# A change to a kernel

A Trainium2 kernel in Tile for eight cores. Each change is traced through the code before it is run; then its result is given, and at the end why.

## The inputs

From the reference program:

~~~python
kernel_name = 'mk_metaformer_d1_conv_nchw2048_r4_c02cf1'
_drawn_inputs = setup_float32
def setup_float32(seed: int=0):
    np.random.seed(seed)
    _w = jnp.asarray
    def _rec_inputs():
        import jax
        import jax.numpy as jnp
        _gk = jax.random.key(0)
        x = -0.0002221 + 1 * jax.random.normal(jax.random.fold_in(_gk, 1), (16, 512, 24, 8), jnp.float32)
        return x
    x = _rec_inputs()
    def _L0_conv_setup():
        import jax, jax.numpy as jnp
        from jax import lax
        import numpy as np
        B, C, H, W = (16, 512, 24, 8)
        CR = C // 8
        key = jax.random.key(0)
        k1, k2, k3, k4 = jax.random.split(key, 4)
        x = jax.random.normal(k1, (B, C, H, W), dtype=jnp.float32)
        fc1_w = jax.random.normal(k2, (CR, C), dtype=jnp.float32) * (1.0 / np.sqrt(C))
        fc2_w = jax.random.normal(k3, (C, CR), dtype=jnp.float32) * (1.0 / np.sqrt(CR))
        sa_w = jax.random.normal(k4, (1, 2, 7, 7), dtype=jnp.float32) * 0.1
        return {'x': x, 'fc1_w': fc1_w, 'fc2_w': fc2_w, 'sa_w': sa_w}
    _L0_conv_all = _L0_conv_setup()
    _L0_conv_in = {k: v for k, v in _L0_conv_all.items() if k in ('fc1_w', 'fc2_w', 'sa_w')}
    del _L0_conv_all
    def _L0_ffn_setup():
        import jax, jax.numpy as jnp
        import numpy as np
        EPS = 1e-05
        def _bitlinear(x, w):
            rms = jax.lax.rsqrt(jnp.maximum(jnp.mean(w * w), EPS))
            w_quant = jnp.clip(jnp.round(w * rms), -1.0, 1.0) / rms
            w_quant = jax.lax.stop_gradient(w_quant - w) + w
            scale = 127.0 / jnp.maximum(jnp.max(jnp.abs(x), axis=-1, keepdims=True), EPS)
            x_quant = jnp.clip(jnp.round(x * scale), -128.0, 127.0) / scale
            x_quant = jax.lax.stop_gradient(x_quant - x) + x
            return jnp.einsum('bsd,fd->bsf', x_quant, w_quant)
        key = jax.random.key(0)
        k1, k2, k3 = jax.random.split(key, 3)
        n_embd, d_ff = (512, 2048)
        B, S = (4, 512)
        x = jax.random.normal(k1, (B, S, n_embd), dtype=jnp.float32)
        w1 = jax.random.normal(k2, (d_ff, n_embd), dtype=jnp.float32) * 0.02
        w2 = jax.random.normal(k3, (n_embd, d_ff), dtype=jnp.float32) * 0.02
        return {'x': x, 'w1': w1, 'w2': w2}
    _L0_ffn_all = _L0_ffn_setup()
    _L0_ffn_in = {k: v for k, v in _L0_ffn_all.items() if k in ('w1', 'w2')}
    del _L0_ffn_all
    return {'x': x, 'L0_conv_fc1_w': _L0_conv_in['fc1_w'], 'L0_conv_fc2_w': _L0_conv_in['fc2_w'], 'L0_conv_sa_w': _L0_conv_in['sa_w'], 'L0_ffn_w1': _L0_ffn_in['w1'], 'L0_ffn_w2': _L0_ffn_in['w2']}
def setup_float32(seed=0):
    import zlib
    import numpy as np
    out = dict(_drawn_inputs(seed))
    spreads = {}
    factors = {}
    for name, (base, spread) in spreads.items():
        noise = np.random.default_rng([zlib.crc32(name.encode()), seed]).standard_normal(out[name].shape)
        drawn = base * np.exp(spread * noise) if base else spread * noise
        out[name] = jnp.asarray(drawn.astype(out[name].dtype))
    for name, factor in factors.items():
        out[name] = (out[name] * factor).astype(out[name].dtype)
    return out
def setup_inputs():
    return {k: jnp.asarray(v).astype(jnp.bfloat16) for k, v in setup_float32(0).items()}
~~~

## The kernel

This version passes the check below.

~~~python
import concourse.bass as bass
from concourse import mybir
from concourse.libnrt import (
    PhysicalAddress,
    get_dma_mask_from_physical,
    logical_to_physical_core_id,
)
from concourse.masks import make_identity
F32 = mybir.dt.float32
BF = mybir.dt.bfloat16
FP16 = mybir.dt.float16
ALU = mybir.AluOpType
ACT = mybir.ActivationFunctionType
AX = mybir.AxisListType
MAGIC = 1536.0
MESH = ("core_a", "core_b", "hbm")
PIECES = {0: [(0, 0, 128), (1, 0, 64)], 1: [(1, 64, 128), (2, 0, 128)]}
def input_shard_spec():
    return {
        "x": (MESH, None, None, None),
        "L0_ffn_w1": (MESH, None),
        "L0_ffn_w2": (None, MESH),
    }
def kernel(tc, ins, outs):
    nc = tc.nc
    x, fc1, fc2, saw = ins["x"], ins["L0_conv_fc1_w"], ins["L0_conv_fc2_w"], ins["L0_conv_sa_w"]
    w1, w2 = ins["L0_ffn_w1"], ins["L0_ffn_w2"]
    out = outs[0]
    V, S, T, G, SY = nc.vector, nc.scalar, nc.tensor, nc.gpsimd, nc.sync
    ET = mybir.EngineType
    with (
        tc.sbuf_pool(name="const", bufs=1) as cp,
        tc.tile_pool(name="dram", bufs=1, space=bass.MemoryType.DRAM) as dp,
        tc.psum_pool(name="ps", bufs=1) as pp,
    ):
        def psA(shape, dt, name):
            return pp.tile(shape, dt, tag="A", bufs=4, name=name)
        def psT(shape, dt, name):
            return pp.tile(shape, dt, tag="T", bufs=2, name=name)
        def psM(shape, dt, name):
            return pp.tile(shape, dt, tag="M", bufs=2, name=name)
        def sb(shape, dt, name):
            return cp.tile(shape, dt, name=name, tag=name, bufs=1)
        sumall = [sb([1, 8, 2], F32, f"sumall{k}") for k in range(2)]
        w1all = [sb([128, 8, 4, 128], BF, f"w1all{i}") for i in range(2)]
        w2all = sb([128, 8, 2, 512], BF, "w2all")
        gath = [[sb([128, 4, 384], BF, f"gath{k}{d}") for d in range(2)] for k in range(4)]
        xs = sb([128, 2, 4, 192], BF, "xs")
        xv = x.rearrange("b (p j) h w -> p b j (h w)", j=4)
        w1r = sb([128, 2, 512], BF, "w1r")
        w2r = sb([128, 4, 256], BF, "w2r")
        fc1r = sb([64, 512], BF, "fc1r")
        fc2r = sb([128, 4, 64], BF, "fc2r")
        pad = sb([94, 15], BF, "pad")
        V.memset(pad[:], 0.0)
        for ch in range(2):
            (SY if ch else S).dma_start(out=pad[ch * 47 + 20:ch * 47 + 27, 4:11], in_=saw[0, ch])
        SY.dma_start(out=xs[:, 0], in_=xv[:, 0])
        SY.dma_start(out=xs[:, 1], in_=xv[:, 1])
        SY.dma_start(out=w1r[:], in_=w1.rearrange("(i p) c -> p i c", i=2))
        SY.dma_start(out=fc1r[:], in_=fc1[:, :])
        SY.dma_start(out=fc2r[:], in_=fc2.rearrange("(p j) r -> p j r", j=4))
        cc_cm = tc.collective(
            replica_groups=[list(range(8))],
            shared_outs=[*[t[:] for t in sumall], *[t[:] for t in w1all], w2all[:], *[g[:] for p in gath for g in p]], sems=13)
        cc = cc_cm.__enter__()
        ms_cm = tc.manual_schedule(engines={ET.PE, ET.DVE, ET.Activation, ET.Pool})
        ms_cm.__enter__()
        warm = sb([128, 1], F32, "warm")
        V.memset(warm[:], 0.0)
        S.activation(warm[:], warm[:], ACT.Gelu)
        idb = sb([128, 128], BF, "idb")
        make_identity(nc, idb[:])
        ones = sb([128, 128], F32, "ones")
        V.memset(ones[:], 1.0)
        nhalf = sb([128, 1], F32, "nhalf")
        V.memset(nhalf[:], -0.5)
        eps2 = sb([128, 1], F32, "eps2")
        V.memset(eps2[:], 1e-5)
        phalf = sb([128, 1], F32, "phalf")
        V.memset(phalf[:], 0.5)
        idh = sb([128, 128], FP16, "idh")
        make_identity(nc, idh[:])
        rev = sb([96, 96], BF, "rev")
        G.memset(rev[:], 0.0)
        G.affine_select(out=rev[:], in_=rev[:], compare_op=ALU.not_equal, fill=1.0,
                        base=-95, pattern=[[1, 96]], channel_multiplier=1)
        sel = sb([128, 3, 2], BF, "sel")
        V.memset(sel[:], 0.0)
        V.memset(sel[:, 0, 0:1], 1.0)
        V.memset(sel[0:64, 1, 0:1], 1.0)
        V.memset(sel[64:128, 1, 1:2], 1.0)
        V.memset(sel[:, 2, 1:2], 1.0)
        NP = 47 * 15
        pd = dp.tile([94, 15], BF, name="pd")
        S.dma_start(out=pd[:], in_=pad[:])
        S.dma_start(out=w2r[:], in_=w2.rearrange("(p j) f -> p j f", j=4))
        traw = []
        for hf in range(2):
            t = sb([96, 2, 360], BF, f"thalf{hf}")
            for ch in range(2):
                src = pd[0:1, 0:1]
                src = bass.AP(tensor=src.tensor, offset=src.offset + ch * NP + hf * 12 * 15,
                              ap=[[15, 12], [1, 8], [1, 353]])
                SY.dma_start(out=t[:, ch, 0:353], in_=src)
            traw.append(t)
        xt = [sb([128, 512], BF, f"xt{c}") for c in range(3)]
        xn = [sb([128, 512], BF, f"xn{c}") for c in range(3)]
        px, stt, mv, rs1 = {}, {}, {}, {}
        pT = [pp.tile([128, 2, 384], BF, tag="A", bufs=4, name=f"xnT{h}") for h in range(2)]
        def x_transposes(c, psl, v):
            if c not in px:
                px[c] = (psA if c == 2 else psT)([128, 512], BF, "xp")
            for j in range(4):
                T.transpose(px[c][psl, j * 128:(j + 1) * 128], v[:, j, :], idb[:])
        def ln1_bn(c):
            st = stt[c] = sb([128, 6], F32, f"st{c}")
            V.bn_stats(st[:], px[c][:])
            if c < 2:
                S.copy(xt[c][:], px[c][:])
        def ln1_stats(c, mid=None):
            st = stt[c]
            m = mv[c] = sb([128, 2], F32, f"mv{c}")
            V.bn_aggr(m[:], st[:])
            if mid:
                mid()
            V.tensor_scalar(out=m[:, 1:2], in0=m[:, 1:2], scalar1=1e-6, scalar2=None, op0=ALU.add)
            rs1[c] = sb([128, 1], F32, f"rs{c}")
            G.tensor_tensor(out=rs1[c][:], in0=m[:, 1:2], in1=nhalf[:], op=ALU.pow)
        def ln1_apply(c):
            V.tensor_scalar(out=xn[c][:], in0=(px if c == 2 else xt)[c][:], scalar1=mv[c][:, 0:1], scalar2=rs1[c][:],
                            op0=ALU.subtract, op1=ALU.mult)
        def ln1_transposes(c):
            for j in range(4):
                T.transpose(pT[j // 2][:, j % 2, c * 128:(c + 1) * 128], xn[c][:, j * 128:(j + 1) * 128], idb[:])
        ssum = sb([128, 2], F32, "ssum")
        mysum = sb([1, 2, 2], F32, "mysum")
        def sumsq(k, w):
            junk = sb([128, 1024], BF, f"sqw{k}")
            S.activation(junk[:], w, ACT.Square, accum_out=ssum[:, k:k + 1])
        def send_sum(k):
            pm = psM([1, 2], F32, "pm_sum")
            for n in range(2):
                T.matmul(pm[:, n:n + 1], lhsT=ones[:, 0:1], rhs=ssum[:, k:k + 1], start=True, stop=True)
            return pm
        def send_sum2(k, pm):
            (S.copy if k else V.tensor_copy)(mysum[:, k, :], pm[:])
            inc = cc.remote_dma_broadcast_einops(sumall[k][:], mysum[:, k, :], remote_sem=cc.sems[k],
                                                 repeat="R p f -> S p R f")
            cc.wait_inc(cc.sems[k], inc, acquire=[sumall[k][:]])
        th = [sb([128, 1], F32, f"th{k}") for k in range(2)]
        th2 = [sb([128, 1], F32, f"th2{k}") for k in range(2)]
        def threshold(k):
            pm = psM([128, 16], F32, "pm_bc")
            T.matmul(pm[:], lhsT=ones[0:1, :], rhs=sumall[k][:].rearrange("o r k -> o (r k)"), start=True, stop=True)
            return pm
        ggs = [sb([128, 1], F32, f"gg{k}") for k in range(2)]
        def threshold2(k, pm, step):
            gg = ggs[k]
            if step == 0:
                V.tensor_reduce(gg[:], pm[:], axis=AX.X, op=ALU.add)
                return
            V.tensor_scalar(out=gg[:], in0=gg[:], scalar1=0.125 / (2048 * 512), scalar2=0.25e-5, op0=ALU.mult, op1=ALU.max)
            G.tensor_tensor(out=th[k][:], in0=gg[:], in1=phalf[:], op=ALU.pow)
        def rms_scale(k):
            G.tensor_scalar(out=th2[k][:], in0=th[k][:], scalar1=2.0 if k else 2.0 / 512.0, scalar2=0.0, op0=ALU.mult, op1=ALU.add)
        def ternary(k, wt, allt, sem, name, E, mid=None, fill=lambda n: None):
            sh = [128, 4, wt.shape[-1]] if k == 0 else list(wt.shape)
            pos = sb(sh, BF, f"wpos{name}")
            neg = sb(sh, BF, f"wneg{name}")
            q = sb(sh, BF, f"wq{name}")
            fill(0)
            E.tensor_scalar(out=pos[:], in0=wt, scalar1=th[k][:], scalar2=None, op0=ALU.is_gt)
            fill(1)
            E.tensor_scalar(out=neg[:], in0=wt, scalar1=-1.0, scalar2=th[k][:], op0=ALU.mult, op1=ALU.is_gt)
            fill(2)
            if mid:
                mid()
            E.tensor_tensor(out=q[:], in0=pos[:], in1=neg[:], op=ALU.subtract)
            fl = allt[:].rearrange("p r a b -> p r (a b)")
            inc = cc.remote_dma_broadcast_einops(fl, q[:].rearrange("p a b -> p (a b)"),
                                                 remote_sem=sem, repeat="R p f -> S p R f")
            cc.wait_inc(sem, inc, acquire=[allt[:]])
        thalf = []
        def conv_compact():
            for hf in range(2):
                tcmp = sb([96, 2, 24, 8], BF, f"tcmp{hf}")
                G.tensor_copy(tcmp[:], traw[hf][:].rearrange("p c (h w) -> p c h w", w=15)[:, :, :, 0:8])
                thalf.append(tcmp[:].rearrange("p c h w -> p c (h w)"))
        tz = {}
        TZ = {"A": (0, 0, 0, 128, 0), "B": (0, 0, 128, 64, 0), "C": (1, 64, 0, 64, 64), "D": (1, 0, 64, 128, 64)}
        for name in "ABCD":
            tz[name] = sb([128, 2, 256], BF, f"tz{name}")
            V.memset(tz[name][:, :, 192 * (1 - TZ[name][0]):192 * (1 - TZ[name][0]) + 64], 0.0)
        def toeplitz(name):
            b, prow, t0, nt, c0 = TZ[name]
            pt = psT([128, 2, 192], BF, "tzp")
            for ch in range(2):
                for hf in range(2):
                    T.matmul(
                        pt[prow:prow + nt, ch, 96 * (1 - hf):96 * (1 - hf) + 96],
                        lhsT=thalf[hf][:, ch, t0:t0 + nt], rhs=rev[:], is_transpose=True)
            S.copy(tz[name][prow:prow + nt, :, c0:c0 + 192], pt[prow:prow + nt, :, :])
        x1 = [sb([128, 512], BF, f"x1_{c}") for c in range(3)]
        xsum = [sb([128, 1], F32, f"xsum{c}") for c in range(3)]
        yy = [sb([128, 512], BF, f"yy_{c}") for c in range(3)]
        xnT = sb([128, 4, 384], BF, "xnT")
        pool = [sb([128, 4, 2], BF, f"pool{b}") for b in range(2)]
        hs = [sb([64, 1], BF, f"hs{b}") for b in range(2)]
        tca = [sb([128, 512], BF, f"tca{b}") for b in range(2)]
        cak2 = [sb([128, 4], BF, f"cak2{b}") for b in range(2)]
        ssb = [sb([128, 2, 2], BF, f"ssb{b}") for b in range(2)]
        tg = [sb([128, 2], F32, f"tg{b}") for b in range(2)]
        pca = {}
        def at_avg(b):
            pv = psM([128, 4], F32, "pm_avg")
            cs = [c for c, _, _ in PIECES[b]]
            for j in range(4):
                for n, c in enumerate(cs):
                    T.matmul(pv[:, j:j + 1], lhsT=xn[c][:, j * 128:(j + 1) * 128], rhs=sel[:, c, b:b + 1],
                             start=(n == 0), stop=(n == len(cs) - 1))
            S.mul(pool[b][:, :, 0], pv[:], 1.0 / 192.0)
        def at_xnT(b):
            bs = slice(b * 192, (b + 1) * 192)
            for h in range(2):
                S.copy(xnT[:, 2 * h:2 * h + 2, bs], pT[h][:, :, bs])
        fold = sb([128, 4, 168], BF, "fold")
        def at_max_fold(b, step):
            o = b * 192
            if step == 0:
                V.tensor_tensor(out=fold[:, :, 0:96], in0=xnT[:, :, o:o + 96], in1=xnT[:, :, o + 96:o + 192], op=ALU.max)
            elif step == 1:
                V.tensor_tensor(out=fold[:, :, 96:144], in0=fold[:, :, 0:48], in1=fold[:, :, 48:96], op=ALU.max)
            elif step == 2:
                V.tensor_tensor(out=fold[:, :, 144:168], in0=fold[:, :, 96:120], in1=fold[:, :, 120:144], op=ALU.max)
            else:
                V.tensor_reduce(pool[b][:, :, 1], fold[:, :, 144:168], axis=AX.X, op=ALU.max)
        def at_max(b, h):
            bs = slice(b * 192, (b + 1) * 192)
            V.tensor_reduce(pool[b][:, 2 * h:2 * h + 2, 1], pT[h][:, :, bs], axis=AX.X, op=ALU.max)
        def at_fc1(b):
            ph = psM([64, 2], F32, "pm_h")
            for j in range(4):
                T.matmul(ph[:], lhsT=fc1T[:, j, :], rhs=pool[b][:, j, :], start=(j == 0), stop=(j == 3))
            return ph
        def at_relu(b, ph):
            hr = sb([64, 2], F32, f"hr{b}")
            V.tensor_scalar(out=hr[:], in0=ph[:], scalar1=0.0, scalar2=0.0, op0=ALU.max, op1=ALU.add, accum_out=hs[b][:])
        def at_fc2(b):
            pc = pca[b] = psA([128, 512], F32, "pca")
            T.matmul(pc[:], lhsT=hs[b][:].to_broadcast([64, 128]), rhs=fc2T[:], start=True, stop=True)
            pk = psM([128, 4], F32, "pm_col")
            for j in range(4):
                T.matmul(pk[:, j:j + 1], lhsT=fc2T[:, j * 128:(j + 1) * 128], rhs=hs[b][:], start=True, stop=True)
            S.activation(tca[b][:], pc[:], ACT.Tanh, scale=0.5)
            cak = sb([128, 4], F32, f"cak{b}")
            S.activation(cak[:], pk[:], ACT.Tanh, scale=0.5)
            return cak
        def at_gain(b, cak):
            V.tensor_scalar(out=tca[b][:], in0=tca[b][:], scalar1=1.0, scalar2=None, op0=ALU.add)
            V.tensor_scalar(out=cak2[b][:], in0=cak[:], scalar1=0.5 / 512, scalar2=0.5 / 512, op0=ALU.mult, op1=ALU.add)
        def at_mean(b):
            psv = psM([128, 2], F32, "pm_sv")
            if b == 0:
                cols = [(0, 0, 128), (1, 128, 192)]
            else:
                cols = [(0, 128, 256), (1, 256, 384)]
            for n, k0, k1_ in cols:
                for j in range(4):
                    T.matmul(psv[0:k1_ - k0, n:n + 1], lhsT=xnT[:, j, k0:k1_], rhs=cak2[b][:, j:j + 1], start=(j == 0), stop=(j == 3))
            for n, k0, k1_ in cols:
                S.copy(ssb[b][0:k1_ - k0, 0, n:n + 1], psv[0:k1_ - k0, n:n + 1])
        def at_y(b):
            for n, (c, p0, p1) in enumerate(PIECES[b]):
                V.tensor_tensor_reduce(out=yy[c][p0:p1, :], in0=tca[b][p0:p1, :], in1=xn[c][p0:p1, :], scale=0.5,
                                       scalar=-3.0e38, op0=ALU.mult, op1=ALU.max,
                                       accum_out=ssb[b][p0:p1, 1, n:n + 1])
        def at_conv(b, n):
            pg = psM([128, 1], F32, "pm_g")
            k = 0
            for ch in range(2):
                for pn, (tn, (c, p0, p1)) in enumerate(zip("AB" if b == 0 else "CD", PIECES[b])):
                    T.matmul(pg[:], lhsT=tz[tn][p0:p1, ch, n * 128:(n + 1) * 128],
                             rhs=ssb[b][p0:p1, ch, pn:pn + 1], start=(k == 0), stop=(k == 3))
                    k += 1
            S.activation(tg[b][:, n:n + 1], pg[:], ACT.Tanh, scale=0.5)
        def at_gate(b, n):
            V.tensor_scalar(out=tg[b][:, n:n + 1], in0=tg[b][:, n:n + 1], scalar1=0.5, scalar2=0.5, op0=ALU.mult, op1=ALU.add)
        def at_out(b, n):
            c, p0, p1 = PIECES[b][n]
            V.scalar_tensor_tensor(out=x1[c][p0:p1, :], in0=yy[c][p0:p1, :], scalar=tg[b][p0:p1, n:n + 1],
                                   in1=xt[c][p0:p1, :], op0=ALU.mult, op1=ALU.add, accum_out=xsum[c][p0:p1, :])
        w1v = [w[:].rearrange("p r j f -> p j r f") for w in w1all]
        q1T = [sb([128, 4, 128], BF, f"q1T{c}") for c in range(3)]
        q2T = [sb([128, 16, 128], BF, f"q2T{c}") for c in range(3)]
        k1 = [sb([128, 1], F32, f"k1{c}") for c in range(3)]
        hm = [sb([128, 8], F32, f"hm{c}") for c in range(3)]
        hmj = [sb([128, 4], F32, f"hmj{c}") for c in range(3)]
        k1a = [sb([128, 1], F32, f"k1a{c}") for c in range(3)]
        hh = [sb([128, 2048], BF, f"h{c}") for c in range(3)]
        def norm2(c, fill=lambda n: None):
            xc = sb([128, 512], BF, f"xc{c}")
            fill(0)
            V.tensor_scalar(out=xc[:], in0=x1[c][:], scalar1=512.0, scalar2=xsum[c][:], op0=ALU.mult, op1=ALU.subtract)
            fill(1)
            am = sb([128, 4], F32, f"am{c}")
            V.tensor_reduce(am[:, 0:1], xc[:], axis=AX.X, op=ALU.max, apply_absolute_value=True)
            fill(2)
            V.tensor_scalar(out=am[:, 1:2], in0=am[:, 0:1], scalar1=512.0 * 1e-5 * (1e-5 ** 0.5), scalar2=1.0 / 127.0,
                            op0=ALU.max, op1=ALU.mult)
            fill(3)
            V.reciprocal(am[:, 2:3], am[:, 1:2])
            q1 = sb([128, 512], FP16, f"q1{c}")
            V.tensor_scalar(out=q1[:], in0=xc[:], scalar1=am[:, 2:3], scalar2=MAGIC, op0=ALU.mult, op1=ALU.add)
            return q1, am, xc
        vsum = [sb([128, 2], F32, f"vs{c}") for c in range(3)]
        def norm2_sq(c, xc):
            sqc = sb([128, 512], BF, f"sqc{c}")
            S.activation(sqc[:], xc[:], ACT.Square, scale=1.0 / 512.0, accum_out=vsum[c][:, 0:1])
            S.activation(vsum[c][:, 1:2], vsum[c][:, 0:1], ACT.Identity, scale=1.0 / 512.0, bias=eps2[:])
        def norm2_rs(c, am):
            vs = vsum[c]
            G.tensor_tensor(out=k1a[c][:], in0=am[:, 1:2], in1=th2[0][:], op=ALU.mult)
            rs = sb([128, 1], F32, f"rs2{c}")
            G.tensor_tensor(out=rs[:], in0=vs[:, 1:2], in1=nhalf[:], op=ALU.pow)
            return rs
        def fc1_transposes():
            pt = psT([128, 4, 64], BF, "fc1p")
            for j in range(4):
                T.transpose(pt[:, j, :], fc1r[:, j:512:4], idb[0:64, 0:64])
            S.copy(fc1T[:], pt[:])
        def fc2_transposes():
            pt = psT([64, 512], BF, "fc2p")
            for j in range(4):
                T.transpose(pt[:, j * 128:(j + 1) * 128], fc2r[:, j, :], idb[:])
            S.copy(fc2T[:], pt[:])
        fc1T = sb([128, 4, 64], BF, "fc1T")
        fc2T = sb([64, 512], BF, "fc2T")
        w1t = sb([128, 4, 256], BF, "w1t")
        w2t = sb([128, 2, 512], BF, "w2t")
        def w1_transposes():
            pt = psT([128, 4, 256], BF, "w1p")
            for j in range(4):
                for i in range(2):
                    T.transpose(pt[:, j, i * 128:(i + 1) * 128], w1r[:, i, j:512:4], idb[:])
            S.copy(w1t[:], pt[:])
        def w2_transposes():
            pt = psA([128, 2, 512], BF, "w2p")
            for j in range(4):
                for i in range(2):
                    T.transpose(pt[:, i, j * 128:(j + 1) * 128], w2r[:, j, i * 128:(i + 1) * 128], idb[:])
            return pt
        def q1_transposes(c, q1):
            for h in range(2):
                pq = psT([128, 2, 128], FP16, "q1p")
                for j in range(2):
                    jj = 2 * h + j
                    T.transpose(pq[:, j, :], q1[:, jj * 128:(jj + 1) * 128], idh[:])
                S.activation(q1T[c][:, 2 * h:2 * h + 2, :], pq[:], ACT.Copy, bias=-MAGIC)
        def k1_scale(c, am, rs):
            G.tensor_tensor(out=k1[c][:], in0=k1a[c][:], in1=rs[:], op=ALU.mult)
        def mm1_group(c, n, mid=None):
            pa = psA([128, 512], F32, "pa")
            for j in range(4):
                T.matmul(pa[:], lhsT=q1T[c][:, j, :], rhs=w1v[n // 2][:, j, 4 * (n % 2):4 * (n % 2) + 4, :], start=(j == 0), stop=(j == 3))
                if mid and j in mid:
                    mid[j]()
            S.activation(hh[c][:, n * 512:(n + 1) * 512], pa[:], ACT.Gelu, scale=k1[c][:])
        def hmax(c, n):
            V.tensor_reduce(hm[c][:, n:n + 1], hh[c][:, n * 512:(n + 1) * 512], axis=AX.X, op=ALU.max, apply_absolute_value=True)
        q2 = [sb([128, 2048], FP16, f"q2{c}") for c in range(3)]
        def quant2(c):
            m = hm[c]
            V.tensor_scalar(out=hmj[c][:], in0=m[:, 0:4], scalar1=1.0 / 127.0, scalar2=1e-5 / 127.0,
                            op0=ALU.mult, op1=ALU.max, accum_out=m[:, 5:6])
            V.reciprocal(m[:, 6:7], m[:, 5:6])
            for hf in range(2):
                hs_ = slice(hf * 1024, (hf + 1) * 1024)
                V.tensor_scalar(out=q2[c][:, hs_], in0=hh[c][:, hs_], scalar1=m[:, 6:7], scalar2=MAGIC, op0=ALU.mult, op1=ALU.add)
            G.tensor_tensor(out=m[:, 7:8], in0=m[:, 5:6], in1=th2[1][:], op=ALU.mult)
        def q2_transposes(c, hf, eng):
            pq = psT([128, 8, 128], FP16, "q2p")
            for k in range(8):
                T.transpose(pq[:, k, :], q2[c][:, (hf * 8 + k) * 128:(hf * 8 + k + 1) * 128], idh[:])
            dst = q2T[c][:, hf * 8:hf * 8 + 8, :]
            if eng is S:
                S.activation(dst, pq[:], ACT.Copy, bias=-MAGIC)
            else:
                V.tensor_scalar(out=dst, in0=pq[:], scalar1=-MAGIC, scalar2=None, op0=ALU.add)
        oT = {(b, hf): sb([128, 2, 192], BF, f"oT{b}{hf}") for b in range(2) for hf in range(2)}
        oo = [sb([128, 512], BF, f"o{c}") for c in range(3)]
        ov = out.rearrange("(r b) (p j) h w -> b p r (j h w)", b=2, j=4)
        def send(b, hf):
            k = 2 * b + hf
            sems = cc.sems[5 + 2 * k:7 + 2 * k]
            src = oT[b, hf][:].rearrange("p j t -> p (j t)")
            dst = ov[b][:, :, hf * 384:(hf + 1) * 384]
            for arm in tc.SwitchCoreId([ET.Pool, ET.SP], n=256):
                node = arm.node_id_4
                rank = arm.logical % 8
                home = arm.logical - rank
                phys = [logical_to_physical_core_id(home + r, node, trn_type="TRN2") for r in range(8)]
                masks = [get_dma_mask_from_physical(p, phys[0]) for p in phys]
                if rank == 0:
                    cc.wait_entry_barrier(synchronizes=[g[:] for g in gath[k]])
                    SY.dma_start(out=dst[:, 0, :], in_=src)
                    for d, first in ((0, 1), (1, 0)):
                        total = sum(bin(m).count("1") for m in masks[4 * d + first:4 * d + 4])
                        cc.wait_inc(sems[d], total, acquire=[gath[k][d][:]])
                        SY.dma_start(out=dst[:, 4 * d + first:4 * d + 4, :], in_=gath[k][d][:, first:4, :])
                else:
                    pa = PhysicalAddress.from_phys(phys[0], node_id=node)
                    cc.remote_dma(gath[k][rank // 4][:, rank % 4, :], src, remote_sem=sems[rank // 4], pid=pa.pnc,
                                  routing_id=pa.rid, dma_engine_mask=masks[rank])
        def mm2(c, cs_, mid=None):
            po = psA([128, cs_.stop - cs_.start], F32, "po")
            for k in range(16):
                n, rr = k // 4, k % 4
                T.matmul(po[:], lhsT=q2T[c][:, k, :], rhs=w2all[:, 4 * (n % 2) + rr, n // 2, cs_], start=(k == 0), stop=(k == 15))
                if mid and k in mid:
                    mid[k]()
            V.scalar_tensor_tensor(out=oo[c][:, cs_], in0=po[:], scalar=hm[c][:, 7:8], in1=x1[c][:, cs_], op0=ALU.mult, op1=ALU.add)
        def out_half(c, hf):
            pq = psT([128, 2, 128], BF, "op")
            for j in range(2):
                jj = 2 * hf + j
                T.transpose(pq[:, j, :], oo[c][:, jj * 128:(jj + 1) * 128], idb[:])
            if c == 0:
                S.copy(oT[0, hf][:, :, 0:128], pq[:])
            elif c == 1:
                S.copy(oT[0, hf][:, :, 128:192], pq[:, :, 0:64])
                S.copy(oT[1, hf][:, :, 0:64], pq[:, :, 64:128])
            else:
                S.copy(oT[1, hf][:, :, 64:192], pq[:])
        H0, H1, FULL = slice(0, 256), slice(256, 512), slice(0, 512)
        x_transposes(0, slice(0, 128), xs[:, 0, :, 0:128])
        x_transposes(1, slice(0, 64), xs[:, 0, :, 128:192])
        ln1_bn(0)
        ln1_stats(0)
        x_transposes(1, slice(64, 128), xs[:, 1, :, 0:64])
        x_transposes(2, slice(0, 128), xs[:, 1, :, 64:192])
        sumsq(0, w1r[:].rearrange("p i c -> p (i c)"))
        ln1_bn(1)
        ln1_stats(1)
        ln1_apply(0)
        w1_transposes()
        pm = send_sum(0)
        send_sum2(0, pm)
        ln1_apply(1)
        ln1_transposes(0)
        fc1_transposes()
        sumsq(1, w2r[:].rearrange("p i c -> p (i c)"))
        ln1_transposes(1)
        ln1_bn(2)
        at_max(0, 0)
        ln1_stats(2, lambda: at_max(0, 1))
        at_avg(0)
        fc2_transposes()
        pm = threshold(0)
        ph = at_fc1(0)
        threshold2(0, pm, 0)
        threshold2(0, pm, 1)
        at_relu(0, ph)
        pm1 = send_sum(1)
        at_xnT(0)
        conv_compact()
        send_sum2(1, pm1)
        cak = at_fc2(0)
        ln1_apply(2)
        ln1_transposes(2)
        at_xnT(1)
        toeplitz("A")
        toeplitz("B")
        at_avg(1)
        ternary(0, w1t[:, :, 0:128], w1all[0], cc.sems[2], "1a", V)
        at_gain(0, cak)
        at_mean(0)
        at_y(0)
        rms_scale(0)
        at_conv(0, 0)
        at_conv(0, 1)
        pend = {}
        toeplitz("C")
        toeplitz("D")
        def gate0():
            at_max_fold(1, 3)
            at_gate(0, 0)
            at_out(0, 0)
            pend["ph"] = at_fc1(1)
            pend["t"] = threshold(1)
            at_relu(1, pend["ph"])
        ternary(0, w1t[:, :, 128:256], w1all[1], cc.sems[3], "1b", V, gate0, lambda n: at_max_fold(1, n))
        cak = at_fc2(1)
        pt = w2_transposes()
        def fill0(n):
            if n == 1:
                threshold2(1, pend["t"], 0)
            elif n == 2:
                threshold2(1, pend["t"], 1)
                rms_scale(1)
        n2 = norm2(0, fill0)
        norm2_sq(0, n2[2])
        rs = norm2_rs(0, n2[1])
        k1_scale(0, n2[1], rs)
        at_gate(0, 1)
        at_gain(1, cak)
        busy = psM([128, 512], F32, "busy")
        T.matmul(busy[:], lhsT=idb[:], rhs=xn[0][:], start=True, stop=True)
        q1_transposes(0, n2[0])
        at_mean(1)
        S.copy(w2t[:, 0], pt[:, 0])
        at_y(1)
        T.matmul(busy[:], lhsT=idb[:], rhs=xn[0][:], start=True, stop=True)
        at_out(0, 1)
        mm1_group(0, 0, {1: lambda: at_conv(1, 0), 3: lambda: at_conv(1, 1)})
        S.copy(xt[2][:], px[2][:])
        S.copy(w2t[:, 1], pt[:, 1])
        def fill1(n):
            if n == 3:
                at_gate(1, 1)
        at_gate(1, 0)
        at_out(1, 0)
        n2 = norm2(1, fill1)
        ternary(1, w2t[:], w2all, cc.sems[4], "2", V)
        mm1_group(0, 1)
        norm2_sq(1, n2[2])
        rs = norm2_rs(1, n2[1])
        k1_scale(1, n2[1], rs)
        mm1_group(0, 2)
        at_out(1, 1)
        q1_transposes(1, n2[0])
        mm1_group(0, 3)
        n2 = norm2(2)
        mm1_group(1, 0)
        norm2_sq(2, n2[2])
        rs = norm2_rs(2, n2[1])
        k1_scale(2, n2[1], rs)
        q1_transposes(2, n2[0])
        mm1_group(1, 1)
        hmax(0, 0)
        hmax(0, 1)
        hmax(0, 2)
        hmax(0, 3)
        quant2(0)
        mm1_group(1, 2)
        mm1_group(1, 3)
        hmax(1, 0)
        hmax(1, 1)
        mm1_group(2, 0)
        hmax(1, 2)
        mm1_group(2, 1)
        hmax(1, 3)
        quant2(1)
        mm1_group(2, 2)
        q2_transposes(0, 0, S)
        hmax(2, 0)
        mm1_group(2, 3)
        q2_transposes(0, 1, S)
        hmax(2, 1)
        hmax(2, 2)
        hmax(2, 3)
        quant2(2)
        mm2(0, FULL, {3: lambda: q2_transposes(1, 0, S), 8: lambda: q2_transposes(1, 1, S)})
        mm2(1, H0, {1: lambda: q2_transposes(2, 0, S), 5: lambda: out_half(0, 0), 12: lambda: q2_transposes(2, 1, S)})
        mm2(1, H1, {4: lambda: out_half(0, 1), 9: lambda: (out_half(1, 0), send(0, 0))})
        mm2(2, H0, {6: lambda: (out_half(1, 1), send(0, 1))})
        mm2(2, H1, {6: lambda: (out_half(2, 0), send(1, 0))})
        out_half(2, 1)
        send(1, 1)
        ms_cm.__exit__(None, None, None)
        cc_cm.__exit__(None, None, None)
~~~

## The check

Each version is built for the chip and then run in the instruction-level simulator with its race detector on. The run must end, and the outputs must be finite and agree with the reference within bounds. A version can fail by a data race, a semaphore race, a deadlock, NaN or inf, wrong values, a read of memory that it has not written, or a refusal by the build. The simulator fills memory that was never written with NaN and refuses most reads of bytes that still belong to an earlier tile. Tile gives a tile its slot at its first write; tiles of one tag take their slots in the order in which the code first writes them, while other ready work may be reordered; a deadlock over slots is found when the kernel is built.

## Change 1, to the kernel above

~~~diff
--- before.py
+++ after.py
@@ -506,37 +506,37 @@
         at_gain(1, cak)
         busy = psM([128, 512], F32, "busy")
         T.matmul(busy[:], lhsT=idb[:], rhs=xn[0][:], start=True, stop=True)
+        T.matmul(busy[:, 0:64], lhsT=idb[:], rhs=xn[0][:, 0:64], start=True, stop=True)
         q1_transposes(0, n2[0])
         at_mean(1)
         S.copy(w2t[:, 0], pt[:, 0])
         at_y(1)
-        T.matmul(busy[:], lhsT=idb[:], rhs=xn[0][:], start=True, stop=True)
+        T.matmul(busy[:, 0:320], lhsT=idb[:], rhs=xn[0][:, 0:320], start=True, stop=True)
         at_out(0, 1)
-        mm1_group(0, 0, {1: lambda: at_conv(1, 0), 3: lambda: at_conv(1, 1)})
+        S.copy(w2t[:, 1], pt[:, 1])
         S.copy(xt[2][:], px[2][:])
-        S.copy(w2t[:, 1], pt[:, 1])
+        mm1_group(0, 0, {0: lambda: at_conv(1, 0)})
         def fill1(n):
             if n == 3:
                 at_gate(1, 1)
         at_gate(1, 0)
         at_out(1, 0)
         n2 = norm2(1, fill1)
-        ternary(1, w2t[:], w2all, cc.sems[4], "2", V)
-        mm1_group(0, 1)
         norm2_sq(1, n2[2])
         rs = norm2_rs(1, n2[1])
         k1_scale(1, n2[1], rs)
-        mm1_group(0, 2)
+        mm1_group(0, 1, {0: lambda: at_conv(1, 1)})
+        ternary(1, w2t[:], w2all, cc.sems[4], "2", V)
         at_out(1, 1)
-        q1_transposes(1, n2[0])
+        mm1_group(0, 2, {3: lambda: q1_transposes(1, n2[0])})
         mm1_group(0, 3)
         n2 = norm2(2)
         mm1_group(1, 0)
+        mm1_group(1, 1)
+        q1_transposes(2, n2[0])
         norm2_sq(2, n2[2])
         rs = norm2_rs(2, n2[1])
         k1_scale(2, n2[1], rs)
-        q1_transposes(2, n2[0])
-        mm1_group(1, 1)
         hmax(0, 0)
         hmax(0, 1)
         hmax(0, 2)
~~~

### Trace

1. The diff, hunk by hunk.
 - It adds a matmul into `busy[:, 0:64]` (tag M, PSUM) and narrows the later one to `busy[:, 0:320]`.
 - `S.copy(w2t[:, 1], pt[:, 1])` and `S.copy(xt[2][:], px[2][:])` now precede `mm1_group(0, 0, ...)`.
 - `mm1_group(0, 0)` keeps only `at_conv(1, 0)`, at j=0. `at_conv(1, 1)` moves to `mm1_group(0, 1, {0: ...})`.
 - `norm2_sq/norm2_rs/k1_scale` for piece 1 come before `mm1_group(0, 1)`, and `ternary(1, ..., "2", V)` (`cc.sems[4]`) comes after it.
 - `q1_transposes(1, ...)` moves into `mm1_group(0, 2)` at j=3.
 - `mm1_group(1, 1)` and `q1_transposes(2, ...)` now precede the `norm2_sq` group of piece 2.

2. Are the busy matmuls legal? `busy` is [128, 512] F32, one 2 KiB bank. Columns 0:64 and 0:320 lie inside it, and `xn[0][:, 0:64]` and `[:, 0:320]` were written by `ln1_apply(0)`. Each has `start=True, stop=True`, and nothing reads the result. The Trainium skill's PSUM page says such a start clears only the written-bits of that bank, and no other group is open in it. This closes.

3. Tag M has two slots. First writes now run: `busy`, `psv` of `at_mean(1)`, `pg` of `at_conv(1,0)`, `pg` of `at_conv(1,1)`. `busy` is last written before `mm1_group(0, 0)`, so the first `pg` can take its slot after PE is done. The second `pg` can take the slot of `psv`, whose readers are the `S.copy` calls into `ssb[1]`; these come earlier on Activation. No cycle appears.

4. Tag A, four slots, first writes: `pT0`, `pT1`, `px[2]`, `pca0`, `pca1`, `w2p`, then the `pa` tiles. The last readers of `w2p` and `px[2]` are the two copies, now ahead of the first `Gelu` on Activation. Releases become earlier relative to the pa stream, and neither copy waits on a `pa`. This closes.

5. Does `at_conv` inside an accumulation group disturb `pa`? With `mid={0: ...}`, PE issues the j=0 matmul into `pa`, four matmuls into `pg`, then j=1..3 into `pa`. `pa` has tag A and `pg` tag M, so two live tiles are in different banks. The tanh precedes the Gelu on Activation and waits on `pg`. Closed.

6. Late binding of `n2`: the lambda `q1_transposes(1, n2[0])` is called during `mm1_group(0, 2)`, before `n2 = norm2(2)`, so it gets piece 1. `q1_transposes(2, n2[0])` follows `norm2(2)`. `q1T[1]` and `k1[1]` are written before `mm1_group(1, 0)`; `q1T[2]` and `k1[2]` before `mm1_group(2, 0)`. Nothing here is read early.

7. Who writes `tg[1]`, and when is it read? `at_conv(b, n)` ends with `S.activation(tg[b][:, n:n + 1], pg[:], ACT.Tanh, scale=0.5)`. `at_gate(b, n)` reads and rewrites that column: `V.tensor_scalar(out=tg[b][:, n:n + 1], in0=tg[b][:, n:n + 1], ...)`.
 - Column 0: `at_conv(1, 0)` in `mm1_group(0, 0)`, then `at_gate(1, 0)`, then `at_out(1, 0)`. In order.
 - Column 1: `n2 = norm2(1, fill1)` calls `fill(0)` to `fill(3)`; `fill1` acts at `n == 3` with `at_gate(1, 1)`, ahead of `V.reciprocal`. The only producer, `at_conv(1, 1)`, is now called in `mm1_group(0, 1, {0: ...})`, after `norm2(1, fill1)` has returned.

8. Could anything else have filled column 1, or could dependencies reorder the pair? `tg` comes from `sb(...)`, a private tag with one buffer, and no memset touches it. Only `at_conv` and `at_gate` write it. Dependencies follow traced order, so the later tanh becomes a write after the gate's read instead of its source; the gate waits for nothing from column 1. The tile already has its slot through column 0, so allocation does not hide this. `at_gate(1, 1)` therefore reads 128 partitions of four never-written bytes, which hold NaN in the simulator.

9. What would follow: the tanh then overwrites column 1, and `at_out(1, 1)` multiplies by raw tanh rather than 0.5·tanh+0.5. Piece 2 would be finite but wrong, a later symptom.

10. The remaining place: `ternary(1, ...)` moves in the code but still has `th[1]` from `threshold2(1, ..., 1)` and both halves of `w2t` ahead of it. `at_out(1, 1)` still precedes `norm2(2)`. Both close.

11. Ranking: the unwritten read in step 7 is certain on every schedule and occurs before the ungated value can reach an output. The forecast is a read of never-written memory at `at_gate(1, 1)`, ahead of wrong values.

Verdict before the run: it reads memory that it has not written, or goes out of bounds (chance of passing: 3 in 100).

### Result

The version read memory that it had not written, or went out of bounds.

~~~text
concourse.bass_interp.WorkerFailure: Worker process crashed during simulation: 2 (exit code 1), 4 (exit code 1), 5 (exit code 1), 6 (exit code 1), 7 (exit code 1)
Worker 2 raised RuntimeError: Attempt to read data for sbuf tensor tg1_220 (id: 75) accessed memory that's uninitialized
(The other workers' errors are in this exception's `raised`, and on stderr.)
~~~

## Trying a fix

Step 7 found this fault. Worker 2's `tg1_220` is the tile `tg[1]`, whose column 1 `at_gate(1, 1)` reads inside `norm2(1, fill1)`. The repair must put that gate after the moved `at_conv(1, 1)` and before `at_out(1, 1)`, leaving the matmul order of the change intact.

~~~diff
--- before.py
+++ after.py
@@ -517,10 +517,7 @@
         S.copy(xt[2][:], px[2][:])
         mm1_group(0, 0, {0: lambda: at_conv(1, 0)})
-        def fill1(n):
-            if n == 3:
-                at_gate(1, 1)
         at_gate(1, 0)
         at_out(1, 0)
-        n2 = norm2(1, fill1)
+        n2 = norm2(1)
         norm2_sq(1, n2[2])
         rs = norm2_rs(1, n2[1])
@@ -528,4 +525,5 @@
         mm1_group(0, 1, {0: lambda: at_conv(1, 1)})
         ternary(1, w2t[:], w2all, cc.sems[4], "2", V)
+        at_gate(1, 1)
         at_out(1, 1)
         mm1_group(0, 2, {3: lambda: q1_transposes(1, n2[0])})
~~~

The tanh of `at_conv(1, 1)` now precedes the gate, and `at_out(1, 1)` reads the gated column before `norm2(2)` needs `x1[2]`. `norm2(1)` needs only `x1[1]`, completed by `at_out(1, 0)`. No tile or count is added. The remaining risk is a slot cycle or race in the reordered groups that the early failure hid; the tag M and A first writes and the engine orders show none. Chance of passing: 90 in 100.

The patched version passed the check.

The run confirms that the gate now follows its tanh. No chip ran the patched version. The patch cures the fault: the gate now waits for the tanh whose result it reads. The try says that `norm2(1)` needs only `x1[1]`; it also reads `xsum[1]`, which `at_out(1, 0)` completes as well. It takes `at_gate(1, 1)` out of the `norm2(1)` fill and puts it behind `ternary(1, ...)` on DVE, so that fill slot is given up. The entry `3: lambda: at_conv(1, 1)` in `mm1_group(0, 0, ...)` is another place to mend, at the price of undoing that move.

## Why change 1 failed

Dependencies follow the order in which the code is written, so a producer has to be traced before its reader, column by column. Before the change, the entry `3: lambda: at_conv(1, 1)` in `mm1_group(0, 0, ...)` stood ahead of `fill1` and protected the gate.

A chip would be harmed too (not run). By the code's order the tanh overwrites the gate's result, and `at_out(1, 1)` multiplies by raw tanh.

The trace in hindsight. The forecast was right. Steps 7 and 8 decided it. Step 4 is false in two details. It says "the two copies, now ahead of the first `Gelu` on Activation", but the warm-up `S.activation(warm[:], warm[:], ACT.Gelu)` is first; the copies are ahead of the first `mm1_group` Gelu. Its order of first writes is also wrong: `x_transposes(2, ...)` writes `px[2]` before `ln1_transposes(0)` writes `pT[0]` and `pT[1]`. Neither touches the finding. The result settles that a private one-buffer tile with one column written is still checked for the other. The patched version passed with the rest of the reordering in place, so no second fault was hidden behind the first under this check. Step 9's wrong values stay not run.

To carry over. When a producer call is moved between callbacks of later groups, find every reader of its output, those inside fill callbacks of other helpers included, and check that the new call is still traced before the first of them, column by column.
